# A change to a kernel

A Trainium2 kernel in Tile. Each change is traced through the code before it is run; then its result is given, and at the end why.

## The inputs

From the reference program:

~~~python
kernel_name = 'mk_seq_postln_d1_jaxref_r8_14a54f'
~~~

The reference program's inputs, by name, type and shape:

~~~text
L0_attn_hidden_states: float32 [2, 512, 512]
L0_attn_Wq: float32 [512, 4096]
L0_attn_Wk: float32 [512, 1024]
L0_attn_Wv: float32 [512, 1024]
L0_attn_Wo: float32 [4096, 512]
L0_ffn_W_base: float32 [512, 512]
L0_ffn_b_base: float32 [512]
L0_ffn_W_router: float32 [8, 512]
L0_ffn_b_router: float32 [8]
L0_ffn_lora_A: float32 [8, 512, 16]
L0_ffn_lora_B: float32 [8, 16, 512]
~~~

## The kernel

This version passes the check below.

~~~python
from contextlib import ExitStack, nullcontext
import concourse.bass as bass
import concourse.tile as tile
from concourse import bass_isa, mybir
from concourse.masks import make_identity
from concourse._compat import with_exitstack
F32 = mybir.dt.float32
F32R = mybir.dt.float32r
F16 = mybir.dt.float16
I32 = mybir.dt.int32
BF16 = mybir.dt.bfloat16
AF = mybir.ActivationFunctionType
ALU = mybir.AluOpType
AX = mybir.AxisListType
P = 128
NB, S, HID = 2, 512, 512
NT = S // P
KC = HID // P
NG = 8
HPG = 4
NE, NR = 8, 16
NL = NE * NR + NE
NRAW = 10
NQ = 6
SCALE = float(P) ** -0.5
NEG = -1.0e30
BIG = 3.0e38
EPS = 1e-5
TOP = 14
CUT = 2.0**-24
@with_exitstack
def kernel_body(
    ctx: ExitStack,
    tc: tile.TileContext,
    x: bass.AP,
    xt: bass.AP,
    wq: bass.AP,
    wk: bass.AP,
    wv: bass.AP,
    wo: bass.AP,
    w_base: bass.AP,
    lar_in: bass.AP,
    bias_in: bass.AP,
    lora_b: bass.AP,
    out: bass.AP,
):
    nc = tc.nc
    const = ctx.enter_context(tc.tile_pool(name="const", bufs=1))
    sb = ctx.enter_context(tc.tile_pool(name="sb", bufs=1))
    ps = ctx.enter_context(tc.tile_pool(name="ps", bufs=1, space=bass.MemoryType.PSUM))
    x_rows = x.rearrange("b (t p) d -> (b t) p d", p=P)
    out_rows = out.rearrange("b (t p) d -> (b t) p d", p=P)
    warm = const.tile([P, S], BF16, tag="warm", name="warm")
    nc.vector.memset(warm, 0.0)
    wps = ps.tile([P, S], F32, tag="PV", name="wps", bufs=1)
    for j in range(6):
        nc.tensor.matmul(wps, warm[:, :P], warm, start=True, stop=True)
    ident = const.tile([P, P], F32, tag="ident", name="ident")
    make_identity(nc, ident)
    mask = const.tile([P, S], F32, tag="mask", name="mask")
    nc.gpsimd.memset(mask, 0.0)
    nc.gpsimd.affine_select(
        out=mask[:, S - P : S], in_=mask[:, S - P : S], pattern=[[-1, P]],
        compare_op=ALU.is_ge, fill=NEG, base=0, channel_multiplier=1,
    )
    cmh = const.tile([P, 1], F32, tag="cmh", name="cmh")
    nc.gpsimd.memset(cmh, -0.5)
    acc = {}
    def f(ap):
        return ap.bitcast(F32)
    hist = []
    def sync_load(dst, src):
        with tc.issue_after(hist[-2]) if len(hist) > 1 else nullcontext():
            return nc.sync.dma_start(dst, src)
    def sync_transpose(dst, src):
        hist.append(nc.sync.dma_start_transpose(dst, src).ins)
    def load_raw(src, name):
        raw = sb.tile([P, 512], F32, tag="raw", name=f"raw_{name}", bufs=NRAW)
        sync_load(raw, src if len(src.shape) == 2 else src.rearrange("p a c -> p (a c)"))
        return raw
    def split(hi, lo, view):
        nc.gpsimd.tensor_scalar(hi, view, 1.0, 1.0, ALU.mult, ALU.mult)
        nc.gpsimd.tensor_tensor(lo, view, f(hi), ALU.subtract)
    def split16(hi, lo, view, by, fast=False):
        if fast:
            nc.scalar.activation(hi, view, AF.Copy, scale=by)
        nc.gpsimd.tensor_scalar(view, view, by, 1.0, ALU.mult, ALU.mult)
        if not fast:
            nc.gpsimd.tensor_scalar(hi, view, 1.0, 1.0, ALU.mult, ALU.mult)
        nc.gpsimd.tensor_tensor(lo, view, hi, ALU.subtract)
    def amax(dst, view):
        nc.vector.tensor_reduce(dst, view, AX.X, ALU.max, apply_absolute_value=True)
    def scales(sc, mx, n, name):
        al = sb.tile([P, 8], F32, tag="al", name=f"al{name}", bufs=2)
        nc.gpsimd.partition_all_reduce(al[:, :n], mx, P, bass_isa.ReduceOp.max)
        nc.vector.tensor_scalar(
            sc[:, 1, :n].bitcast(I32), al[:, :n].bitcast(I32), 0x7F800000, None, ALU.bitwise_and
        )
        nc.vector.tensor_scalar(sc[:, 0, :n], sc[:, 1, :n], 2.0**-46, 2.0**-TOP, ALU.max, ALU.mult)
        nc.vector.reciprocal(sc[:, 1, :n], sc[:, 0, :n])
        return sc
    W, SC = {}, {}
    def source(g, j):
        if j < 4:
            return wq[g * HPG + j]
        if j < 6:
            return (wk, wv)[j - 4][g]
        r0 = (g * HPG + j - 6) * P
        return wo[r0 : r0 + P, :]
    def w_tile(g, j):
        shape = [P, 2, KC, P] if j < 6 else [P, 2, HID]
        tag, bufs = ("w", 12) if j < 6 else ("wo", 8)
        W[(g, j)] = sb.tile(shape, F16, tag=tag, name=f"w{g}_{j}", bufs=bufs)
        return [W[(g, j)][:, q].rearrange("p a c -> p (a c)") if j < 6 else W[(g, j)][:, q] for q in range(2)]
    def prepare(g, js):
        raws = [load_raw(source(g, j), f"{g}_{j}") for j in js]
        yield
        name = f"{g}_{js[0]}"
        rows = js[0] >= 6
        mx = sb.tile([P, 8], F32, tag="mx", name=f"mx{name}", bufs=2)
        for k, (j, raw) in enumerate(zip(js, raws)):
            j = k + 1 if rows else j
            amax(mx[:, j : j + 1], raw)
            if k % 2:
                yield
        sc = sb.tile([P, 2, 8], F32, tag="sc", name=f"sc{name}", bufs=8)
        if rows:
            amax(mx[:, 0:1], mx[:, 1:5])
        scales(sc, mx[:, : 1 if rows else 6], 1 if rows else 6, name)
        SC[(g, rows)] = sc
        yield
        for k, (j, raw) in enumerate(zip(js, raws)):
            j = 0 if rows else j
            split16(*w_tile(g, js[k]), raw, sc[:, 1, j : j + 1], g == 0)
            if k % 2:
                yield
    def run(gen):
        for _ in gen:
            pass
    xT, XS, CK = {}, {}, {}
    def load_xT(b, tag, bufs):
        raws = []
        for c in range(KC):
            raw = sb.tile([P, S], F32, tag=tag, name=f"xraw{b}_{c}_{tag}", bufs=bufs)
            if b == 0 and tag == "acc" and c % 2:
                nc.scalar.dma_start(raw, xt[b, :, c, :])
            else:
                sync_load(raw, xt[b, :, c, :])
            raws.append(raw)
        return raws
    def halves(tags, name, shape):
        return [sb.tile(shape, F32R, tag=t, name=f"{name}{q}", bufs=n) for q, (t, n) in enumerate(tags)]
    def split32(hi, lo, view, engine):
        nc.scalar.copy(hi, view)
        engine.tensor_tensor(lo, view, f(hi), ALU.subtract)
    def x_factors(b, sc, col):
        xs = sb.tile([P, 4], F32, tag=f"xs{b}", name=f"xs{b}")
        t = sc[:, 0, col : col + 1]
        nc.vector.tensor_scalar(xs[:, 0:1], t, t, -SCALE * 2.0**48, ALU.mult, ALU.mult)
        nc.vector.tensor_scalar(xs[:, 1:2], t, 2.0**24, None, ALU.mult)
        XS[b] = (xs[:, 0:1], xs[:, 1:2], sc[:, 1, col : col + 1])
        ck = sb.tile([P, 8], F32, tag=f"ck{b}", name=f"ck{b}")
        nc.vector.tensor_scalar(
            ck[:, :6], SC[(0, False)][:, 1, :6], sc[:, 1, col : col + 1], CUT, ALU.mult, ALU.mult
        )
        CK[b] = ck
    def convert_x(b):
        raws = load_xT(b, "raw", NRAW)
        yield
        xT[b] = sb.tile([P, 2, KC, S], F16, tag=f"xT{b}", name=f"xT{b}")
        for c in range(KC):
            split16(xT[b][:, 0, c, :], xT[b][:, 1, c, :], raws[c], XS[b][2], True)
            if c % 2:
                yield
    def load_x(b):
        for t in range(b * NT, b * NT + NT):
            acc[t] = sb.tile([P, HID], F32, tag="acc", name=f"acc{t}", bufs=8)
            sync_load(acc[t], x_rows[t])
    def mm3(dst, pairs, first=True, last=True):
        n = len(pairs)
        for j, (a, b) in enumerate(pairs):
            nc.tensor.matmul(dst, a, b, start=first and j == 0, stop=last and j == n - 1)
    def cut_psum(hi, lo, psrc, by):
        nc.scalar.activation(hi, psrc, AF.Copy, scale=by)
        nc.vector.scalar_tensor_tensor(lo, psrc, by, hi, ALU.mult, ALU.subtract)
    KT, QT, VT, LM = {}, {}, {}, {}
    WR, XR = {}, {}
    def project(dst, g, b, j):
        pairs = []
        for c in range(KC):
            if g:
                w2, x2 = W[(g, j)], xT[b]
                wh, wl, xh, xl = w2[:, 0, c, :], w2[:, 1, c, :], x2[:, 0, c, :], x2[:, 1, c, :]
            else:
                wh, wl, xh, xl = (a[:, c, :] for a in (*WR[j], *XR[b]))
            pairs += [(wh, xh), (wh, xl), (wl, xh)]
        mm3(dst, pairs)
    def cut(b, g, j):
        return CUT if g else CK[b][:, j : j + 1]
    def factors(g, b):
        lm = sb.tile([P, 8], F32, tag="lm", name=f"lm{g}_{b}", bufs=3)
        sc = SC[(g, False)]
        nc.vector.tensor_scalar(lm[:, 4:5], sc[:, 0, 4:5], XS[b][0], None, ALU.mult)
        nc.vector.tensor_scalar(lm[:, 0:4], sc[:, 0, 0:4], lm[:, 4:5], -(2.0**-80), ALU.mult, ALU.min)
        LM[(g, b)] = lm
    def pj(name, tag="pj"):
        return ps.tile([P, S], F32, tag=tag, name=name, bufs={"pj": 2, "S": 4}.get(tag, 1))
    def mul_k(g, b, tag="pj"):
        pk = pj(f"pk{g}_{b}", tag)
        project(pk, g, b, 4)
        return pk
    def end_k(g, b, pk):
        k2 = sb.tile([P, 2, S], F16, tag="K", name=f"k{g}_{b}", bufs=2)
        cut_psum(k2[:, 0, :], k2[:, 1, :], pk, cut(b, g, 4))
        KT[(g, b)] = k2
    def mul_q(g, b, h, tag="pj"):
        pq = pj(f"pq{g}_{b}_{h}", tag)
        project(pq, g, b, h)
        return pq
    def end_q(g, b, h, pq):
        q2 = sb.tile([P, 2, S], F16, tag="Q", name=f"q{g}_{b}_{h}", bufs=NQ)
        cut_psum(q2[:, 0, :], q2[:, 1, :], pq, cut(b, g, h))
        QT[(g, b, h)] = q2
    def mul_v(g, b, tag="pj"):
        pv = pj(f"pvp{g}_{b}", tag)
        project(pv, g, b, 5)
        return pv
    def end_v(g, b, pv):
        v2 = sb.tile([P, 2, S], F16, tag="V2", name=f"v2{g}_{b}")
        cut_psum(v2[:, 0, :], v2[:, 1, :], pv, cut(b, g, 5))
        vt = sb.tile([P, 2 * NT, P], F16, tag="VT", name=f"vt{g}_{b}", bufs=2)
        sync_transpose(vt, v2.rearrange("p a s -> p (a s)"))
        VT[(g, b)] = vt
    def proj(g, b, j):
        if j == 4:
            factors(g, b)
            end_k(g, b, mul_k(g, b))
        elif j == 5:
            end_v(g, b, mul_v(g, b))
        else:
            end_q(g, b, j, mul_q(g, b, j))
    PT = {}
    def unit_a(g, b, i):
        n = P * (i + 1)
        k2, lm = KT[(g, b)], LM[(g, b)]
        phl = sb.tile([P, 2, HPG, n], F16, tag="PHL", name=f"phl{g}_{b}_{i}", bufs=2)
        es = []
        st = sb.tile([P, 4, HPG], F32, tag="ast", name=f"ast{g}_{b}_{i}", bufs=3)
        for h in range(HPG):
            q2 = QT[(g, b, h)]
            sc = ps.tile([P, S], F32, tag="S", name=f"s{g}_{b}_{i}_{h}", bufs=4)
            qs = slice(i * P, (i + 1) * P)
            mm3(sc[:, :n], [
                (q2[:, 0, qs], k2[:, 0, :n]),
                (q2[:, 0, qs], k2[:, 1, :n]),
                (q2[:, 1, qs], k2[:, 0, :n]),
            ])
            nc.vector.tensor_tensor_reduce(
                out=sc[:, :n], in0=sc[:, :n], in1=mask[:, S - n :], scale=lm[:, h : h + 1], scalar=BIG,
                op0=ALU.add, op1=ALU.min, accum_out=st[:, 0, h : h + 1],
            )
            nc.scalar.activation(
                sc[:, :n], sc[:, :n], AF.Exp, bias=st[:, 0, h : h + 1], scale=-1.0, accum_out=st[:, 1, h : h + 1]
            )
            es.append(sc)
            if h % 2 == 0:
                continue
            nc.vector.reciprocal(st[:, 2, h - 1 : h + 1], st[:, 1, h - 1 : h + 1])
            rec = st[:, 2, h - 1 : h + 1]
            nc.vector.scalar_tensor_tensor(st[:, 3, h - 1 : h + 1], rec, 32768.0, rec, ALU.mult, ALU.max)
            for j in (h - 1, h):
                cut_psum(phl[:, 0, j, :], phl[:, 1, j, :], es[j][:, :n], st[:, 3, j : j + 1])
        pt = sb.tile([P, 2, HPG, i + 1, P], F16, tag="PT", name=f"pt{g}_{b}_{i}", bufs=2)
        sync_transpose(
            pt.rearrange("p a h t q -> p (a h t) q"), phl.rearrange("p a h n -> p (a h n)")
        )
        PT[(g, b, i)] = pt
    OT = {}
    def unit_b(g, b, i):
        vt = VT[(g, b)]
        pt = PT.pop((g, b, i))
        pv = ps.tile([P, HPG, P], F32, tag="PV", name=f"pv{g}_{b}_{i}")
        pairs = []
        for kt in range(i + 1):
            vh, vl = vt[:, kt, :], vt[:, NT + kt, :]
            pairs += [(vh, pt[:, 0, :, kt, :]), (vh, pt[:, 1, :, kt, :]), (vl, pt[:, 0, :, kt, :])]
        mm3(pv, pairs)
        o2 = sb.tile([P, 2, HPG, P], F16, tag="O", name=f"o{g}_{b}_{i}", bufs=2)
        cut_psum(o2[:, 0], o2[:, 1], pv, 2.0**-15)
        OT[(g, b, i)] = o2
    def out_factor(g, b):
        lm = LM[(g, b)]
        nc.vector.tensor_scalar(
            lm[:, 7:8], SC[(g, False)][:, 0, 5:6], XS[b][1], SC[(g, True)][:, 0, 0:1], ALU.mult, ALU.mult
        )
    def unit_c(g, b, i, first):
        o2 = OT.pop((g, b, i))
        if first:
            out_factor(g, b)
        pw = ps.tile([P, HID], F32, tag="wo", name=f"pw{g}_{b}_{i}", bufs=1)
        pairs = []
        for h in range(HPG):
            w2 = W[(g, 6 + h)]
            pairs += [(o2[:, 0, h, :], w2[:, 0, :]), (o2[:, 0, h, :], w2[:, 1, :]), (o2[:, 1, h, :], w2[:, 0, :])]
        mm3(pw, pairs)
        a = acc[b * NT + i]
        nc.vector.scalar_tensor_tensor(a, pw, LM[(g, b)][:, 7:8], a, ALU.mult, ALU.add)
    F = {}
    def ffn_setup():
        base = [sb.tile([P, KC, HID], F32R, tag=f"base{q}", name=f"base{q}") for q in range(2)]
        for c in range(KC):
            split(base[0][:, c, :], base[1][:, c, :], load_raw(w_base[:, c, :], f"base{c}"))
            yield
        lar = sb.tile([P, KC, NL], F32, tag="lar", name="lar")
        sync_load(lar, lar_in)
        F["base"], F["lar"] = base, lar
        lb = sb.tile([P, 2, HID], F32R, tag="lorab", name="lorab")
        split(lb[:, 0, :], lb[:, 1, :], load_raw(lora_b, "lorab"))
        F["lb"] = lb
        bias = sb.tile([P, HID + NE], F32, tag="ffnbias", name="ffnbias")
        sync_load(bias, bias_in.broadcast_to([P, HID + NE]))
        F["bias"] = bias
        kk = sb.tile([P, NE], F32, tag="karr", name="karr")
        for e in range(NE):
            nc.gpsimd.memset(kk[:, e : e + 1], float(e + 1))
        F["k"] = kk
    def behind(engine):
        return tc.issue_after(next(i for i in reversed(nc.cur_bb.bb.instructions) if i.engine == engine))
    def layernorm(dst, src, name, tail):
        st = sb.tile([P, 12], F32, tag="lnst", name=f"ln{name}", bufs=2)
        nc.vector.bn_stats(st[:, 0:6], src)
        nc.vector.bn_aggr(st[:, 6:8], st[:, 0:6])
        nc.vector.tensor_scalar(st[:, 9:10], st[:, 7:8], EPS, None, ALU.add)
        with tc.high_priority():
            nc.gpsimd.tensor_tensor(st[:, 8:9], st[:, 9:10], cmh, ALU.pow)
        yield
        with nullcontext() if tail else behind(mybir.EngineType.DVE):
            nc.vector.tensor_scalar(dst, src, st[:, 6:7], st[:, 8:9], ALU.subtract, ALU.mult)
    def ffn(t, tail):
        base, lar, lb, bias, kk = F["base"], F["lar"], F["lb"], F["bias"], F["k"]
        a = acc[t]
        yield from layernorm(a, a, f"a{t}", tail)
        px = ps.tile([P, KC, P], F32, tag="S" if tail else "wo", name=f"px{t}", bufs=4 if tail else 1)
        for c in range(KC):
            nc.tensor.transpose(px[:, c, :], a[:, c * P : (c + 1) * P], ident)
        xf = sb.tile([P, KC, P], F32, tag="xf", name=f"xf{t}")
        x2 = sb.tile([P, 2, KC, P], F32R, tag="x2", name=f"x2{t}")
        nc.scalar.copy(xf, px)
        nc.scalar.copy(x2[:, 0], px)
        nc.vector.tensor_tensor(x2[:, 1], px, f(x2[:, 0]), ALU.subtract)
        nc.gpsimd.tensor_tensor(a, a, bias[:, :HID], ALU.add)
        yield
        pb = ps.tile([P, NL], F32, tag="S" if tail else "pj", name=f"pb{t}", bufs=4 if tail else 2)
        mm3(pb, [(xf[:, c, :], lar[:, c, :]) for c in range(KC)])
        def base_part():
            pa = ps.tile([P, HID], F32, tag="pj", name=f"pa{t}", bufs=2)
            pairs = []
            for c in range(KC):
                xh, xl = x2[:, 0, c, :], x2[:, 1, c, :]
                pairs += [(xh, base[0][:, c, :]), (xh, base[1][:, c, :]), (xl, base[0][:, c, :])]
            mm3(pa, pairs, last=False)
            return pa
        if tail:
            pa = base_part()
        r = sb.tile([P, 6, NE], F32, tag="rt", name=f"rt{t}", bufs=2)
        s = sb.tile([P, 4], F32, tag="rs", name=f"rs{t}", bufs=2)
        z, zs, zc, sup, tmp, w = (r[:, j, :] for j in range(6))
        nc.vector.tensor_tensor(z, pb[:, NE * NR :], bias[:, HID:], ALU.add)
        nc.vector.max(zs, z)
        nc.vector.tensor_tensor_scan(zc, zs, zs, 0.0, ALU.add, ALU.bypass)
        nc.vector.tensor_tensor(tmp, zs, kk, ALU.mult)
        nc.vector.scalar_tensor_tensor(sup, tmp, 1.0, zc, ALU.add, ALU.is_gt, accum_out=s[:, 0:1])
        nc.vector.scalar_tensor_tensor(tmp, kk, s[:, 0:1], zc, ALU.is_equal, ALU.mult, accum_out=s[:, 1:2])
        nc.vector.reciprocal(s[:, 3:4], s[:, 0:1])
        nc.vector.tensor_scalar(s[:, 2:3], s[:, 1:2], -1.0, s[:, 3:4], ALU.add, ALU.mult)
        nc.vector.tensor_scalar(w, z, s[:, 2:3], 0.0, ALU.subtract, ALU.max)
        hw = sb.tile([P, NE, NR], F32, tag="hw", name=f"hw{t}")
        nc.vector.tensor_tensor(
            hw, pb[:, : NE * NR].rearrange("p (e r) -> p e r", e=NE),
            w.unsqueeze(2).broadcast_to([P, NE, NR]), ALU.mult,
        )
        yield
        ph = ps.tile([P, P], F32, tag="S" if tail else "wo", name=f"phw{t}", bufs=4 if tail else 1)
        nc.tensor.transpose(ph, hw.rearrange("p e r -> p (e r)"), ident)
        h2 = sb.tile([P, 2, P], F32R, tag="h2", name=f"h2{t}")
        nc.scalar.copy(h2[:, 0, :], ph)
        nc.vector.tensor_tensor(h2[:, 1, :], ph, f(h2[:, 0, :]), ALU.subtract)
        yield
        if not tail:
            pa = base_part()
        mm3(pa, [(h2[:, 0, :], lb[:, 0, :]), (h2[:, 0, :], lb[:, 1, :]), (h2[:, 1, :], lb[:, 0, :])], first=False)
        nc.vector.tensor_tensor(a, a, pa, ALU.add)
        y = sb.tile([P, HID], F32, tag="y", name=f"y{t}", bufs=2)
        yield from layernorm(y, a, f"b{t}", tail)
        nc.sync.dma_start(out_rows[t], y)
        yield
    live = []
    def step_ffn(one=False):
        for gen in live[:1] if one else live[::-1]:
            if next(gen, "end") == "end":
                live.remove(gen)
    groups = [(g, b) for g in range(NG - 2) for b in range(NB)]
    groups += [(g, b) for b in range(NB) for g in (NG - 2, NG - 1)]
    starts = {g: groups.index((g, 0)) for g in range(NG)}
    units = [(g, b, i if (g, b) != groups[-1] else NT - 1 - i) for g, b in groups for i in range(NT)]
    JS = (4, 0, 1, 5, 2, 3)
    x0 = load_xT(0, "acc", 8)
    w0 = {}
    for j in JS:
        w0[j] = load_raw(source(0, j), f"0_{j}")
    x1 = load_xT(1, "acc", 8)
    XR[0] = halves((("base0", 1), ("base1", 1)), "xr0", [P, KC, S])
    XR[1] = halves((("xr0", 1), ("xr1", 1)), "xr1", [P, KC, S])
    def split_w0(j, engine):
        WR[j] = halves((("w", 12), ("w", 12)), f"wr{j}_", [P, KC, P])
        split32(*(a.rearrange("p a c -> p (a c)") for a in WR[j]), w0[j], engine)
    parked = {}
    split_w0(4, nc.gpsimd)
    for c in range(KC):
        split32(*(a[:, c, :] for a in XR[0]), x0[c], nc.vector)
    parked[4] = mul_k(0, 0, "pj")
    for j, tag, engine in (
        (0, "pj", nc.vector), (1, "PV", nc.gpsimd), (5, "wo", nc.vector), (2, "S", nc.gpsimd), (3, "S", nc.gpsimd)
    ):
        split_w0(j, engine)
        parked[j] = mul_v(0, 0, tag) if j == 5 else mul_q(0, 0, j, tag)
    mx = sb.tile([P, 16], F32, tag="mx0", name="mx0")
    for c in range(KC):
        amax(mx[:, 8 + c : 9 + c], x0[c])
    amax(mx[:, 6:7], mx[:, 8:12])
    for j in JS:
        amax(mx[:, j : j + 1], w0[j])
    sc = sb.tile([P, 2, 8], F32, tag="sc0", name="sc0")
    SC[(0, False)] = scales(sc, mx[:, :7], 7, "0")
    x_factors(0, sc, 6)
    factors(0, 0)
    end_k(0, 0, parked[4])
    end_q(0, 0, 0, parked[0])
    end_q(0, 0, 1, parked[1])
    end_v(0, 0, parked[5])
    end_q(0, 0, 2, parked[2])
    end_q(0, 0, 3, parked[3])
    for c in range(KC):
        split32(*(a[:, c, :] for a in XR[1]), x1[c], nc.vector if c % 2 else nc.gpsimd)
        amax(mx[:, 12 + c : 13 + c], x1[c])
    amax(mx[:, 7:8], mx[:, 12:16])
    sc1 = sb.tile([P, 2, 8], F32, tag="sc1", name="sc1")
    x_factors(1, scales(sc1, mx[:, 7:8], 1, "1"), 0)
    load_x(0)
    run(prepare(0, (6, 7, 8, 9)))
    def step_live():
        step_ffn(s < len(units) - NT + LC)
    jobs = []
    def advance():
        for gen in jobs[:1]:
            if next(gen, "end") == "end":
                jobs.remove(gen)
    LB, LC = 1, 2
    for s in range(len(units) + LC):
        if s < len(units):
            g, b, i = units[s]
            k = s // NT
            nx = groups[k + 1] if k + 1 < len(groups) else None
            if s == 0:
                jobs += [convert_x(0), convert_x(1)]
            if s == NT:
                load_x(1)
            if i == 0 and (g, b) != groups[-1]:
                for g2 in range(1, NG):
                    if starts[g2] == k + 2:
                        jobs.append(prepare(g2, JS))
                    if starts[g2] == k + 1:
                        jobs.append(prepare(g2, (6, 7, 8, 9)))
                if k == 8:
                    jobs.append(ffn_setup())
            advance()
            unit_a(g, b, i)
            step_live()
            if nx:
                for j in ((4, 0), (1,), (5,), (2, 3))[i]:
                    proj(*nx, j)
                    advance()
            step_live()
        if s >= LB and s - LB < len(units):
            unit_b(*units[s - LB])
            step_live()
            advance()
        if s >= LC:
            n = s - LC
            u = units[n]
            unit_c(*u, n % NT == 0)
            advance()
            step_live()
            if u == (NG - 1, 1, NT - 1):
                while live:
                    step_ffn(True)
            if u[0] == NG - 1:
                live.append(ffn(u[1] * NT + u[2], u[1] == NB - 1))
    while live:
        step_ffn()
_OUTS = [((2, 512, 512), "float32")]
def _layout(inputs):
    import numpy as np
    a = {k.split("_", 2)[2]: np.asarray(v) for k, v in inputs.items()}
    def blocks(w):
        return w.reshape(KC, P, -1, P).transpose(2, 1, 0, 3)
    def rows(w):
        return w.reshape(KC, P, -1).transpose(1, 0, 2)
    x = a["hidden_states"]
    lar = np.concatenate([a["lora_A"].transpose(1, 0, 2).reshape(HID, NE * NR), a["W_router"].T], axis=1)
    out = {
        "x": x,
        "xt": x.transpose(0, 2, 1).reshape(NB, KC, P, S).transpose(0, 2, 1, 3),
        "wq": blocks(a["Wq"]),
        "wk": blocks(a["Wk"]),
        "wv": blocks(a["Wv"]),
        "wo": a["Wo"],
        "base": rows(a["W_base"].T),
        "lar": rows(lar),
        "bias": np.concatenate([a["b_base"], a["b_router"]])[None, :],
        "lora_b": a["lora_B"].reshape(NE * NR, HID),
    }
    return {k: np.ascontiguousarray(v) for k, v in out.items()}
def kernel(**inputs):
    import numpy as _np
    import concourse.bacc as _bacc
    import concourse.tile as _tile
    from concourse import mybir as _mybir
    from concourse.bass_utils import run_bass_kernel_spmd as _run
    nc = _bacc.Bacc("TRN2", target_bir_lowering=False, num_devices=1)
    arrays, args = {}, []
    for name, a in _layout(inputs).items():
        arrays[f"in_{name}_dram"] = a
        args.append(nc.dram_tensor(f"in_{name}_dram", a.shape, _mybir.dt.from_np(a.dtype), kind="ExternalInput").ap())
    for i, (shape, dtype) in enumerate(_OUTS):
        dt = _mybir.dt.from_np(_np.dtype(dtype))
        args.append(nc.dram_tensor(f"out_{i}_dram", shape, dt, kind="ExternalOutput").ap())
    with _tile.TileContext(nc) as tc:
        kernel_body(tc, *args)
    r = _run(nc, [arrays], core_ids=[0])
    got = tuple(r.results[0][f"out_{i}_dram"] for i in range(len(_OUTS)))
    return got[0]
~~~

## The check

Each version is built for the chip and then run in the instruction-level simulator with its race detector on. The run must end, and the outputs must be finite and agree with the reference within bounds. A version can fail by a data race, a semaphore race, a deadlock, NaN or inf, wrong values, a read of memory that it has not written, or a refusal by the build. The simulator fills memory that was never written with NaN and refuses most reads of bytes that still belong to an earlier tile. Tile gives a tile its slot at its first write; tiles of one tag take their slots in the order in which the code first writes them, while other ready work may be reordered; a deadlock over slots is found when the kernel is built.

## Change 1, to the kernel above

~~~diff
--- before.py
+++ after.py
@@ -1,7 +1,7 @@
 from contextlib import ExitStack, nullcontext
 import concourse.bass as bass
 import concourse.tile as tile
-from concourse import bass_isa, mybir
+from concourse import mybir
 from concourse.masks import make_identity
 from concourse._compat import with_exitstack
 F32 = mybir.dt.float32
@@ -26,8 +26,8 @@
 NEG = -1.0e30
 BIG = 3.0e38
 EPS = 1e-5
-TOP = 14
-CUT = 2.0**-24
+TOP = 15
+CUT = 2.0**-18
 @with_exitstack
 def kernel_body(
     ctx: ExitStack,
@@ -65,6 +65,8 @@
     )
     cmh = const.tile([P, 1], F32, tag="cmh", name="cmh")
     nc.gpsimd.memset(cmh, -0.5)
+    ones = const.tile([P, P], F32, tag="ones", name="ones")
+    nc.gpsimd.memset(ones, 1.0)
     acc = {}
     def f(ap):
         return ap.bitcast(F32)
@@ -91,12 +93,15 @@
     def amax(dst, view):
         nc.vector.tensor_reduce(dst, view, AX.X, ALU.max, apply_absolute_value=True)
     def scales(sc, mx, n, name):
-        al = sb.tile([P, 8], F32, tag="al", name=f"al{name}", bufs=2)
-        nc.gpsimd.partition_all_reduce(al[:, :n], mx, P, bass_isa.ReduceOp.max)
+        sq = sb.tile([P, 8], F32, tag="sq", name=f"sq{name}", bufs=2)
+        nc.vector.tensor_tensor(sq[:, :n], mx, mx, ALU.mult)
+        tot = ps.tile([P, 8], F32, tag="pj", name=f"tot{name}", bufs=2)
+        nc.tensor.matmul(tot[:, :n], ones, sq[:, :n], start=True, stop=True)
         nc.vector.tensor_scalar(
-            sc[:, 1, :n].bitcast(I32), al[:, :n].bitcast(I32), 0x7F800000, None, ALU.bitwise_and
+            sc[:, 1, :n].bitcast(I32), tot[:, :n].bitcast(I32), 24, 23,
+            ALU.logical_shift_right, ALU.logical_shift_left,
         )
-        nc.vector.tensor_scalar(sc[:, 0, :n], sc[:, 1, :n], 2.0**-46, 2.0**-TOP, ALU.max, ALU.mult)
+        nc.vector.tensor_scalar(sc[:, 0, :n], sc[:, 1, :n], 2.0**-109, 2.0 ** (64 - TOP), ALU.max, ALU.mult)
         nc.vector.reciprocal(sc[:, 1, :n], sc[:, 0, :n])
         return sc
     W, SC = {}, {}
@@ -156,8 +161,8 @@
     def x_factors(b, sc, col):
         xs = sb.tile([P, 4], F32, tag=f"xs{b}", name=f"xs{b}")
         t = sc[:, 0, col : col + 1]
-        nc.vector.tensor_scalar(xs[:, 0:1], t, t, -SCALE * 2.0**48, ALU.mult, ALU.mult)
-        nc.vector.tensor_scalar(xs[:, 1:2], t, 2.0**24, None, ALU.mult)
+        nc.vector.tensor_scalar(xs[:, 0:1], t, t, -SCALE / CUT**2, ALU.mult, ALU.mult)
+        nc.vector.tensor_scalar(xs[:, 1:2], t, 1 / CUT, None, ALU.mult)
         XS[b] = (xs[:, 0:1], xs[:, 1:2], sc[:, 1, col : col + 1])
         ck = sb.tile([P, 8], F32, tag=f"ck{b}", name=f"ck{b}")
         nc.vector.tensor_scalar(
~~~

### Trace

1. The diff, hunk by hunk.
 - Import: `bass_isa` is dropped.
 - Constants: `TOP` goes from 14 to 15, `CUT` from 2^-24 to 2^-18.
 - `const` pool: a new tile `ones`, [128,128] F32, memset to 1.0 on GpSimd.
 - `scales`: the SBUF tile `al` (2 slots) and `partition_all_reduce` go. An SBUF tile `sq` [128,8] (2 slots), a VectorE square, a PSUM tile `tot` [128,8] with tag "pj" and bufs=2, and a TensorE matmul come. The mask becomes two shifts, and the floor and factor constants change.
 - `x_factors`: the literals 2^48 and 2^24 become `1/CUT**2` and `1/CUT`.

2. Import. Is `bass_isa` still used? Its only use was `bass_isa.ReduceOp.max` in the removed line. Closed by that removal.

3. `ones`. Who writes it before the matmul reads it? `nc.gpsimd.memset(ones, 1.0)` covers the whole tile, and Tile orders the cross-engine read after it. It adds 512 bytes per partition, while `sq` replaces `al` at equal size. Closed.

4. The matmul operands. `ones` is the stationary operand, K=128 and M=128; `sq[:, :n]` moves n columns, with n = 7, 1 or 6; the output is [128, n] in one 2 KiB bank. TensorE reads SBUF and writes PSUM in fp32, which is legal, and `start=True` clears the bank's bits. For n=6, `mx[:, :6]` has all columns written, since JS = (4,0,1,5,2,3) covers 0..5. For n=7, `mx[:, 6:7]` comes from the amax over `mx[:, 8:12]`. For rows, `mx[:, 0:1]` comes from `mx[:, 1:5]`. No unwritten byte is read.

5. The shifts. Is the exponent arithmetic right? The sum of squares has exponent field E. `>> 24` gives E//2 and `<< 23` puts it back as an exponent field, so the value is 2^(E//2 - 127). With E=2k+1 the root lies in [2^(k-63), 2^(k-62.5)), and with E=2k in [2^(k-63.5), 2^(k-63)). Multiplied by 2^(64-15), sc[0] is 2^(k-63)·2^-15. Any element divided by sc[0] is below 1.42·2^15 = 46341, inside the fp16 maximum of 65504. The floor 2^-109·2^64 = 2^-45 keeps the reciprocal finite. VectorE reads PSUM as I32 at aligned addresses and writes SBUF. Closed.

6. The scaling constants. `cut` returns CUT or CK = sc_w·sc_x·CUT, so a K or Q product carries a factor of CUT each, and `-SCALE / CUT**2` undoes both. V carries one, undone by `1 / CUT` in XS[b][1]. Old values agree: CUT=2^-24 gives 2^48 and 2^24. Consistent.

7. PSUM space. Tags: "PV" 1, "wo" 1, "pj" 2, "S" 4, each one bank: 8 banks of 8. `tot` adds no bank because it shares "pj". The question then is whether a "pj" slot is free whenever `scales` runs.

8. The "pj" slots in the preamble, in code order of first writes.
 - `parked[4] = mul_k(0, 0, "pj")` writes pk0_0 and takes slot 0.
 - In the loop, `(0, "pj", nc.vector)` gives `parked[0] = mul_q(0, 0, 0, "pj")`, pq0_0_0, which takes slot 1.
 - The remaining parked tiles use "PV" (j=1), "wo" (j=5), "S" (j=2) and "S" (j=3).
 - Then `SC[(0, False)] = scales(sc, mx[:, :7], 7, "0")` first-writes tot0, the third "pj" tile.
 Slots 0 and 1 are both held, so tot0 needs pk0_0 or pq0_0_0 to be released.

9. When is pk0_0 released? After its last accessor. Its readers are the two instructions of `cut_psum` in `end_k(0, 0, parked[4])`, written after `scales`, `x_factors` and `factors`. Could the scheduler move them ahead of tot0? `end_k` passes `cut(b, g, 4)`, which for g=0 is `CK[b][:, 4:5]`. CK[0] is written in `x_factors(0, sc, 6)` from `SC[(0, False)][:, 1, :6]` and `sc[:, 1, col : col + 1]`. Those bytes come from `nc.vector.reciprocal(sc[:, 1, :n], sc[:, 0, :n])`, which follows from the shift that reads `tot[:, :n]`. So pk0_0 is released only after tot0 is written.

10. When is pq0_0_0 released? Its readers are in `end_q(0, 0, 0, parked[0])`, with `by` = `CK[0][:, 0:1]`, the same tile with the same origin. Slot 1 also waits on tot0. The cycle is complete: tot0's matmul waits for a "pj" slot; the slot waits for `end_k` or `end_q`; those wait for CK[0]; CK[0] waits for sc0; sc0 waits for tot0. No reordering of ready work breaks it, since every edge is a data dependence or a slot ownership.

11. Did the earlier code have this cycle? Its reduction went through `al` in SBUF on GpSimd and needed no PSUM slot, so the parked tiles could wait for CK harmlessly. The new `tot` in "pj" is what closes the loop.

12. The other `scales` calls. For "1" and for `prepare`, the "pj" tiles ahead of `tot` have readers whose scales come from earlier calls, so a slot would come free. Only the first call is stuck, and it comes first in the program.

13. Forecast. Arithmetic, operands and space hold up. The third "pj" tile, requested while both slots hold parked projections that need its result, blocks on every schedule. Slot allocation should run out of work it can place while the kernel is built, which is a deadlock over slots. It precedes any numerical comparison.

Verdict before the run: it deadlocks (chance of passing: 2 in 100).

### Result

The version deadlocked.

~~~text
DeadlockException: Deadlock detected!
Tile sq0_6_326 (needed by I-327, InstTensorTensor from kernel.py::97) is waiting for a slot of tag 'sq' of pool 'sb' (bufs=2); all of that tag's slots are held by sq0_242, sq1_291.
Tile tot0_244 (needed by I-245, InstMatmult from kernel.py::99) is waiting for a slot of tag 'pj' of pool 'ps' (bufs=2); all of that tag's slots are held by pk0_0_131, pq0_0_0_148.
If the tiles on a line above must be live at the same time, raise bufs= for their tag or give some of them another tag.
  line 543, in kernel: with _tile.TileContext(nc) as tc:
~~~

## Trying a fix

Steps 8 to 10 found this: `tot0_244` needs a "pj" slot, held by `pk0_0_131` and `pq0_0_0_148`; the "sq" line follows from it. "PV" and "wo" are parked too, while "S" has four slots, two unheld, so `tot` belongs there.

~~~diff
--- before.py
+++ after.py
@@ -96,5 +96,5 @@
         sq = sb.tile([P, 8], F32, tag="sq", name=f"sq{name}", bufs=2)
         nc.vector.tensor_tensor(sq[:, :n], mx, mx, ALU.mult)
-        tot = ps.tile([P, 8], F32, tag="pj", name=f"tot{name}", bufs=2)
+        tot = ps.tile([P, 8], F32, tag="S", name=f"tot{name}", bufs=4)
         nc.tensor.matmul(tot[:, :n], ones, sq[:, :n], start=True, stop=True)
         nc.vector.tensor_scalar(
~~~

The first `tot` becomes the third "S" tile, so nothing waits on a parked projection. Later ones meet only "S" tiles whose readers precede them in the code, as `unit_a` consumes its four scores itself. PSUM stays at eight banks. The remaining risks are numerical errors under the new constants, hidden so far, and SBUF space, nearly full with `ones`; hand counts leave both within bounds. Chance of passing: 88 in 100.

The patched version passed the check.

The run confirms that with `tot` under tag "S" the build finishes and the outputs agree; the patched version was not run on a chip. It cures the fault by breaking the cycle itself. It moves the later `scales` calls too, so their `tot` tiles now share slots with the score tiles of `unit_a`; keeping "pj" for those calls and passing "S" for the first would be narrower, but that variant rests on the claim of step 12. The SBUF margin was not printed.

## Why change 1 failed

The rule is that a tile's slot comes free only after the last access to the tile. A new tile of the tag can never be placed if every slot of the tag is held by a tile that still has an access which depends on the new tile. It is slot ownership plus data dependence, both read from the code, and the message confirms the ownership. Before the change the reduction went through `al` in SBUF, so parked projections could hold both "pj" slots harmlessly.

On a chip. The build stops while the instructions are being ordered, so no program exists and nothing reaches a chip.

The trace in hindsight. The forecast was right. Steps 8 to 10 decided it.

Recounted: PSUM tags 1+1+2+4 make 8 banks; 46341 is 1.4142 times 2^15, below 65504; CUT=2^-24 gives back 2^48 and 2^24. Step 5 has two slips, both harmless: 1.42·2^15 is 46531, not 46341, and the floor that the reciprocal reads in `sc[:, 0, :n]` is 2^-109·2^49 = 2^-60, not 2^-45.

Step 12 argued only loosely that the later calls find a "pj" slot. The patched version moves those calls to "S" as well, so its pass does not test that claim. The pass does bear out the shift arithmetic of step 5 and the constants of step 6 for the check's inputs, within its bounds.

To carry over. When a reduction is moved into a PSUM tile of an existing tag, list which tiles hold that tag's slots at that point in code order, and check that at least one slot is free or can come free without the new tile's result. If every slot is held by a tile with a remaining access that needs that result, the build deadlocks.
